# Down-sampling convolution on TensorE: the matmuls whose weights are half zero are narrowed to half-width column tiles and issued in pairs

A Trainium2 kernel in raw Bass, reviewed for correctness before it was run.

## The reference

~~~python
import numpy as np
import jax
import jax.numpy as jnp
def _softmax(x, axis=-1):
    return jax.nn.softmax(x, axis=axis)
def _gelu(x):
    return jax.nn.gelu(x, approximate=True)
def _silu(x):
    return jax.nn.silu(x)
def _sigmoid(x):
    return jax.nn.sigmoid(x)
def _layernorm(x, axis=-1, eps=1e-05):
    m = jnp.mean(x, axis=axis, keepdims=True)
    v = jnp.var(x, axis=axis, keepdims=True)
    return (x - m) / jnp.sqrt(v + eps)
def _scatter_add(tgt, idx, src, axis=0):
    return tgt.at[idx].add(src)
def _segment_sum(src, seg, n):
    return jax.ops.segment_sum(src, seg, n)
kernel_name = 'mk_conv_attn_hybrid_d2_conv_nhwc128_r4_d35eea'
def setup_inputs(seed: int=0):
    np.random.seed(seed)
    _w = jnp.asarray
    def _rec_inputs():
        import jax
        import jax.numpy as jnp
        _gk = jax.random.key(seed)
        x = 0.0001032 + 1 * jax.random.normal(jax.random.fold_in(_gk, 1), (16, 32, 32, 32), jnp.float32)
        return x
    x = _rec_inputs()
    def _L0_conv_setup():
        import jax, jax.numpy as jnp
        import numpy as np
        IN_SIZE = 32
        OUT_SIZE = 32
        FILTER_SIZE = 6
        UP_FACTOR = 2
        DN_FACTOR = 2
        SLOPE = 0.2
        GAIN = float(np.sqrt(2.0))
        def _firwin_kaiser(numtaps, cutoff, width, fs):
            nyq = 0.5 * fs
            atten = 2.285 * (numtaps - 1) * np.pi * (width / nyq) + 7.95
            if atten > 50:
                beta = 0.1102 * (atten - 8.7)
            elif atten > 21:
                beta = 0.5842 * (atten - 21) ** 0.4 + 0.07886 * (atten - 21)
            else:
                beta = 0.0
            c = cutoff / nyq
            alpha = 0.5 * (numtaps - 1)
            m = np.arange(numtaps) - alpha
            h = c * np.sinc(c * m)
            h *= np.kaiser(numtaps, beta)
            h /= h.sum()
            return h.astype(np.float32)
        def _make_filter(size, factor):
            taps = FILTER_SIZE * factor
            f1d = _firwin_kaiser(taps, size / 2.0001, size, size)
            f2d = np.outer(f1d, f1d)[None, None]
            return jnp.asarray(f2d, dtype=jnp.float32)
        def _conv_same(x, f):
            k = f.shape[-1]
            pl = (k - 1) // 2
            pr = k - 1 - pl
            return jax.lax.conv_general_dilated(x, f, (1, 1), [(pl, pr), (pl, pr)])
        key = jax.random.key(seed)
        x = jax.random.normal(key, (16, 32, IN_SIZE, IN_SIZE), dtype=jnp.float32)
        bias = jnp.zeros((1, 32, 1, 1), dtype=jnp.float32)
        up_filter = _make_filter(IN_SIZE, UP_FACTOR)
        dn_filter = _make_filter(OUT_SIZE, DN_FACTOR)
        return {'x': x, 'bias': bias, 'up_filter': up_filter, 'dn_filter': dn_filter}
    _L0_conv_all = _L0_conv_setup()
    _L0_conv_in = {k: v for k, v in _L0_conv_all.items() if k in ('bias', 'up_filter', 'dn_filter')}
    del _L0_conv_all
    def _L1_attn_setup():
        import jax, jax.numpy as jnp
        import numpy as np
        B, S, D = (4, 1024, 32)
        key = jax.random.key(seed)
        kx, kq, kk, kv = jax.random.split(key, 4)
        x = jax.random.normal(kx, (B, S, D), dtype=jnp.float32)
        Wq = jax.random.normal(kq, (D, D), dtype=jnp.float32) * (1.0 / np.sqrt(D))
        Wk = jax.random.normal(kk, (D, D), dtype=jnp.float32) * (1.0 / np.sqrt(D))
        Wv = jax.random.normal(kv, (D, D), dtype=jnp.float32) * (1.0 / np.sqrt(D))
        return {'x': x, 'Wq': Wq, 'Wk': Wk, 'Wv': Wv}
    _L1_attn_all = _L1_attn_setup()
    _L1_attn_in = {k: v for k, v in _L1_attn_all.items() if k in ('Wq', 'Wk', 'Wv')}
    del _L1_attn_all
    def _L1_ffn_setup():
        import jax, jax.numpy as jnp
        import numpy as np
        B, S, D, E, H, O, K = (128, 512, 32, 16, 128, 32, 8)
        key = jax.random.key(seed)
        k0, k1, k2, k3 = jax.random.split(key, 4)
        x = jax.random.normal(k0, (B, S, D), dtype=jnp.float32)
        gate_w = jax.random.normal(k1, (E, D), dtype=jnp.float32) * (1.0 / np.sqrt(D))
        gate_b = jnp.zeros((E,), dtype=jnp.float32)
        weight1 = jax.random.uniform(k2, (E, D + 1, H), dtype=jnp.float32, minval=-1.0, maxval=1.0) * (1.0 / np.sqrt(D + 1))
        weight2 = jax.random.uniform(k3, (E, H + 1, O), dtype=jnp.float32, minval=-1.0, maxval=1.0) * (1.0 / np.sqrt(H + 1))
        return {'x': x, 'gate_w': gate_w, 'gate_b': gate_b, 'weight1': weight1, 'weight2': weight2}
    _L1_ffn_all = _L1_ffn_setup()
    _L1_ffn_in = {k: v for k, v in _L1_ffn_all.items() if k in ('gate_w', 'gate_b', 'weight1', 'weight2')}
    del _L1_ffn_all
    return {'x': x, 'L0_conv_bias': _L0_conv_in['bias'], 'L0_conv_up_filter': _L0_conv_in['up_filter'], 'L0_conv_dn_filter': _L0_conv_in['dn_filter'], 'L1_attn_Wq': _L1_attn_in['Wq'], 'L1_attn_Wk': _L1_attn_in['Wk'], 'L1_attn_Wv': _L1_attn_in['Wv'], 'L1_ffn_gate_w': _L1_ffn_in['gate_w'], 'L1_ffn_gate_b': _L1_ffn_in['gate_b'], 'L1_ffn_weight1': _L1_ffn_in['weight1'], 'L1_ffn_weight2': _L1_ffn_in['weight2']}
def reference(x, L0_conv_bias, L0_conv_up_filter, L0_conv_dn_filter, L1_attn_Wq, L1_attn_Wk, L1_attn_Wv, L1_ffn_gate_w, L1_ffn_gate_b, L1_ffn_weight1, L1_ffn_weight2):
    import jax
    import jax.numpy as jnp
    def _L0_conv_ref(x, bias, up_filter, dn_filter):
        import jax, jax.numpy as jnp
        import numpy as np
        IN_SIZE = 32
        OUT_SIZE = 32
        FILTER_SIZE = 6
        UP_FACTOR = 2
        DN_FACTOR = 2
        SLOPE = 0.2
        GAIN = float(np.sqrt(2.0))
        def _firwin_kaiser(numtaps, cutoff, width, fs):
            nyq = 0.5 * fs
            atten = 2.285 * (numtaps - 1) * np.pi * (width / nyq) + 7.95
            if atten > 50:
                beta = 0.1102 * (atten - 8.7)
            elif atten > 21:
                beta = 0.5842 * (atten - 21) ** 0.4 + 0.07886 * (atten - 21)
            else:
                beta = 0.0
            c = cutoff / nyq
            alpha = 0.5 * (numtaps - 1)
            m = np.arange(numtaps) - alpha
            h = c * np.sinc(c * m)
            h *= np.kaiser(numtaps, beta)
            h /= h.sum()
            return h.astype(np.float32)
        def _make_filter(size, factor):
            taps = FILTER_SIZE * factor
            f1d = _firwin_kaiser(taps, size / 2.0001, size, size)
            f2d = np.outer(f1d, f1d)[None, None]
            return jnp.asarray(f2d, dtype=jnp.float32)
        def _conv_same(x, f):
            k = f.shape[-1]
            pl = (k - 1) // 2
            pr = k - 1 - pl
            return jax.lax.conv_general_dilated(x, f, (1, 1), [(pl, pr), (pl, pr)])
        B, C, H, W = x.shape
        x = x + bias
        x = x.reshape(B * C, 1, H, W)
        x = jnp.repeat(jnp.repeat(x, UP_FACTOR, axis=2), UP_FACTOR, axis=3)
        x = _conv_same(x, up_filter)
        x = jax.nn.leaky_relu(x, negative_slope=SLOPE) * GAIN
        x = _conv_same(x, dn_filter)
        x = x[:, :, ::DN_FACTOR, ::DN_FACTOR]
        return x.reshape(B, C, OUT_SIZE, OUT_SIZE)
    def _L1_attn_ref(x, Wq, Wk, Wv):
        import jax, jax.numpy as jnp
        import numpy as np
        B, S, D = (4, 1024, 32)
        b, s, d = x.shape
        q = jnp.einsum('bsd,ed->bse', x, Wq)
        k = jnp.einsum('bsd,ed->bse', x, Wk)
        v = jnp.einsum('bsd,ed->bse', x, Wv)
        scores = jnp.einsum('bqd,bkd->bqk', q, k) / jnp.sqrt(jnp.float32(d))
        causal = jnp.tril(jnp.ones((s, s), dtype=bool))
        scores = jnp.where(causal, scores, jnp.float32(-jnp.inf))
        weights = jax.nn.softmax(scores.astype(jnp.float32), axis=-1)
        out = jnp.einsum('bqk,bkd->bqd', weights, v)
        return out
    def _L1_ffn_ref(x, gate_w, gate_b, weight1, weight2):
        import jax, jax.numpy as jnp
        import numpy as np
        B, S, D, E, H, O, K = (128, 512, 32, 16, 128, 32, 8)
        Bn, Sn, Dn = x.shape
        logits = jnp.einsum('bsd,ed->bse', x, gate_w) + gate_b
        probs = jax.nn.softmax(logits, axis=1)
        vals, idx = jax.lax.top_k(probs.transpose(0, 2, 1), K)
        topv = vals.transpose(0, 2, 1)
        topi = idx.transpose(0, 2, 1)
        flat_idx = topi.reshape(Bn, K * E)
        gathered = jnp.take_along_axis(x, flat_idx[:, :, None], axis=1)
        gathered = gathered.reshape(Bn, K, E, Dn)
        pooled = jnp.einsum('bked,bke->bed', gathered, topv)
        ones = jnp.ones((E, Bn, 1), dtype=x.dtype)
        h = jnp.concatenate([pooled.transpose(1, 0, 2), ones], axis=-1)
        h = jax.nn.gelu(jnp.einsum('ebd,edh->ebh', h, weight1), approximate=False)
        h = jnp.concatenate([h, ones], axis=-1)
        out = jnp.einsum('ebh,eho->ebo', h, weight2)
        out = out.transpose(1, 0, 2)
        weighted = jnp.einsum('beo,bke->bkeo', out, topv).reshape(Bn, K * E, O)
        outputs = jnp.zeros((Bn, Sn, O), dtype=x.dtype)
        outputs = outputs.at[jnp.arange(Bn)[:, None], flat_idx].add(weighted)
        return outputs
    def _gn(v, G=32, eps=1e-05):
        B_, H_, W_, C_ = v.shape
        g = v.reshape(B_, H_, W_, G, C_ // G)
        m = jnp.mean(g, axis=(1, 2, 4), keepdims=True)
        s = jnp.var(g, axis=(1, 2, 4), keepdims=True)
        return ((g - m) / jnp.sqrt(s + eps)).reshape(v.shape)
    def _ln_c(v, eps=1e-06):
        m = jnp.mean(v, axis=-1, keepdims=True)
        s = jnp.var(v, axis=-1, keepdims=True)
        return (v - m) / jnp.sqrt(s + eps)
    def _ln_t(v, eps=1e-05):
        m = jnp.mean(v, axis=-1, keepdims=True)
        s = jnp.var(v, axis=-1, keepdims=True)
        return (v - m) / jnp.sqrt(s + eps)
    def _to_tokens(v):
        B_, H_, W_, C_ = v.shape
        return v.reshape(B_, H_ * W_, C_)
    def _from_tokens(t, like):
        return t.reshape(like.shape)
    x = x + _L0_conv_ref(_gn(x), L0_conv_bias, L0_conv_up_filter, L0_conv_dn_filter)
    t = _to_tokens(x)
    t = t + _L1_attn_ref(_ln_t(t), L1_attn_Wq, L1_attn_Wk, L1_attn_Wv)
    t = t + _L1_ffn_ref(_ln_t(t), L1_ffn_gate_w, L1_ffn_gate_b, L1_ffn_weight1, L1_ffn_weight2)
    x = _from_tokens(t, x)
    return x
_drawn_inputs = setup_inputs
def setup_inputs(seed=0):
    import zlib
    import numpy as np
    out = dict(_drawn_inputs(seed))
    spreads = {'L0_conv_bias': (0.0, 0.1), 'L1_ffn_gate_b': (0.0, 0.1)}
    factors = {'L1_ffn_gate_w': 8.0, 'L1_ffn_weight1': 8.0, 'L1_ffn_weight2': 8.0}
    for name, (base, spread) in spreads.items():
        noise = np.random.default_rng([zlib.crc32(name.encode()), seed]).standard_normal(out[name].shape)
        drawn = base * np.exp(spread * noise) if base else spread * noise
        out[name] = jnp.asarray(drawn.astype(out[name].dtype))
    for name, factor in factors.items():
        out[name] = (out[name] * factor).astype(out[name].dtype)
    return out
~~~

## The kernel before

This version passed the check below.

Parts that the change does not touch are left out, as marked.

~~~python
from contextlib import ExitStack
import numpy as np
import concourse.bass as bass
from concourse import mybir
F32 = mybir.dt.float32
F16 = mybir.dt.float16
BF16 = mybir.dt.bfloat16
ALU = mybir.AluOpType
ACT = mybir.ActivationFunctionType
X = mybir.AxisListType.X
B, H, W, C = 16, 32, 32, 32
S = H * W
P = 128
R = P // C
JW = W // R
BC = H * JW
GB = 4
G = B // GB
KT = S // P
HB = KT // R
PIECES = ((0, BC), (BC, GB * BC))
TAPS = 12
NS = 7
SPAN = NS + R - 1
AROWS = 2 * NS + 1
TROW = 128
UP_AT, DN_AT = 58, 57
EW = 2 * W + 1
E_ = 16
HID = 128
GE = GB * E_
TOP = 8
LAST_PAIR = (G - 1, 1)
PARTS = ((0, B - GB), (B - GB, B))
POOL_LOW = (0, 2, 3)
SLOT = 1024
BANK = 512
NEG = -1.0e30
SLOPE, GAIN = 0.2, float(np.sqrt(2.0))
EPS = 1e-5
UP_SCALE = DOWN_SCALE = 64.0
PACK = [[8], [7, 1], [6, 2], [5, 3], [4]]
NU = len(PACK)
def packed(u):
    at, out = 0, []
    for n in PACK[u]:
        out.append((n, at))
        at += n * P
    return out
UCOLS = [sum(p) * P for p in PACK]
UOFF = [sum(UCOLS[:u]) for u in range(NU)]
PCOLS = sum(UCOLS)
PLACE = {KT - n: UOFF[u] + at for u in range(NU) for n, at in packed(u)}
C_ID, C_Q, C_QREP, C_MASK, C_AVG, C_BD, C_BDE, C_HALF, C_SUM, C_ROW, C_COLS = 0, 128, 256, 384, 512, 640, 644, 648, 650, 652, 653
def constants():
    q = np.zeros((C, C), np.float64)
    for i in range(C - 1):
        q[:i + 1, i] = 1.0 / np.sqrt((i + 1.0) * (i + 2.0))
        q[i + 1, i] = -(i + 1.0) / np.sqrt((i + 1.0) * (i + 2.0))
    t = np.zeros((P, C_COLS), np.float32)
    t[:, C_ID:C_ID + P] = np.eye(P)
    t[:, C_Q:C_Q + P] = np.kron(np.eye(R), q)
    t[:C, C_QREP:C_QREP + P] = np.tile(q, (1, R))
    t[:, C_MASK:C_MASK + P] = np.triu(np.full((P, P), NEG), 1)
    t[:, C_AVG:C_AVG + P] = np.tile(np.eye(C), (R, R)) / R
    t[:, C_BD:C_BD + GB] = np.kron(np.eye(GB), np.ones((C, 1)))
    t[:GE, C_BDE:C_BDE + GB] = np.kron(np.eye(GB), np.ones((E_, 1)))
    t[:, C_HALF:C_HALF + 2] = np.kron(np.eye(2), np.ones((2 * C, 1)))
    t[C - 1::C, C_SUM:C_SUM + 2] = np.kron(np.eye(2), np.ones((2, 1)))
    t[3 * C + 1, C_ROW] = -1.0
    return t
def batch(ahead, name, *more):
    return lambda t: (name, t + ahead) + more if 0 <= t + ahead < B else None
def group(late, name, *more):
    return lambda t: (name, (t - late) // GB) + more if (t - late) % GB == 0 and 0 <= t - late < B else None
def once(step, name, n):
    return lambda t: (name, n) if t == step else None
FIRST = [("xT", 0), ("gn_mean", 0), ("gn_var", 0), ("U", 0), ("normalise", 0), ("image", 0), ("UU", 0), ("image_low", 0)]
STEP = [batch(4, "up"), once(-3, "xT", 2), batch(2, "z_rstd"), batch(1, "score", 0), batch(0, "prob", 1),
        once(-1, "image", 1), group(7, "select"), group(5, "mean", 1), batch(-1, "low", 4), batch(1, "score", 2),
        batch(0, "low", 0), once(-2, "gn_var", 1), group(6, "logit_max"), group(6, "logit_exp"), group(5, "dev", 1),
        batch(1, "score", 1), once(4, "image", 3), group(7, "route"), once(-2, "gn_mean", 2), batch(-1, "pv"),
        once(-6, "xT", 3), group(4, "mean", 0), batch(2, "split_z"), batch(0, "low", 1), once(3, "gn_var", 3),
        batch(1, "score", 3), once(3, "image_low", 2), batch(0, "prob", 2), batch(1, "score", 4), once(-2, "normalise", 1),
        batch(4, "leak"), batch(0, "prob", 3), once(3, "normalise", 3), once(-4, "dnT", 0), batch(1, "minus_max"),
        batch(3, "down"), once(-2, "small", 1), batch(1, "zV"), once(-1, "image_low", 1), group(7, "wT"), group(5, "uT"),
        batch(0, "low", 2), batch(2, "zK"), batch(0, "low", 3), once(-3, "gn_mean", 1), once(-3, "small", 0),
        once(-2, "small", 2), once(13, "w1", 0), once(-2, "gn_var", 2), once(0, "gn_mean", 3), group(4, "dev", 0),
        once(1, "normalise", 2), batch(1, "shift"), batch(0, "prob", 4), once(-5, "xT", 1), batch(4, "y_split"),
        once(18, "w1", 2), batch(3, "tok"), group(2, "proj", 0), batch(2, "yQ"), group(4, "proj", 1),
        once(5, "image_low", 3), group(5, "logits"), once(14, "w1", 1), group(7, "pool"), once(2, "image", 2),
        batch(1, "prob", 0)]
LAST = [("hidden", 0), ("dev", G - 1, 1), ("uT", G - 1), ("experts", 0), ("logits", G - 1), ("logit_max", G - 1), ("logit_exp", G - 1),
        ("turned", 0), ("select", G - 1), ("route", G - 1), ("scatter", 1), ("wT", G - 1), ("pool", G - 1), ("scatter", 2), ("hidden", 1),
        ("scatter", 0), ("experts", 1), ("turned", 1), ("scatter", G - 1)]
def schedule():
    events = list(FIRST)
    for t in range(-6, B + 4):
        for event in STEP:
            e = event(t)
            if e is not None and e not in LAST:
                events.append(e)
    return events + LAST
EVENTS = schedule()
ON_A = ("xT", "small", "dnT", "gn_mean", "gn_var", "proj", "score", "uT", "shift", "down", "wT", "pool", "yQ",
        "experts", "turned", "scatter")
ON_B = ("up", "prob", "logits", "pv", "tok", "zK", "zV", "hidden")
A = {e: n for n, e in enumerate(e for e in EVENTS if e[0] in ON_A)}
BU = {e: n for n, e in enumerate(e for e in EVENTS if e[0] in ON_B)}
BANKS = 4
ONE_BANK = ("gn_mean", "gn_var", "dnT", "shift", "down", "wT", "pool", "experts", "turned", "tok", "zK", "zV", "hidden")
def place(units):
    bank, user, out = 0, [None] * BANKS, {}
    for n, e in enumerate(units):
# ... lines 115 to 120 left out
        bank = (bank + size) % BANKS
    return out
def nth(*event):
    return [e for e in EVENTS if e[0] == event[0]].index(event) + 1
PLACES = {**place(A), **place(BU)}
LOWS = [(n, i) for n in range(B) for i in range(NU)]
def pool_takes(n, i):
    return i in POOL_LOW and n < B - 1
def hybrid_kernel(nc, x, bias, up_filter, dn_filter, Wq, Wk, Wv, gate_w, gate_b, weight1, weight2, out):
    def by_token(v):
        return v.rearrange("b h w c -> b (h w) c").rearrange("(g b) (a p r) c -> g p b a (r c)", g=G, a=2, r=R)
    x_tokens, out_tokens = by_token(x), by_token(out)
    cst_dram = nc.inline_tensor(constants(), name="shape_constants").ap()
    tables = nc.dram_tensor("filter_tables", (2, AROWS, TROW), F32, kind="Internal").ap()
    with ExitStack() as ctx:
        def sb(name, shape, dt=F32):
            return ctx.enter_context(nc.sbuf_tensor(name, shape, dt))
        def sem(name):
            return ctx.enter_context(nc.semaphore(name))
# ... lines 140 to 156 left out
        UU = sb("UU", [P, 2, SPAN, 2, 2 * W], F16)
        D = sb("D", [P, NS, C])
        D_parts = sb("D_parts", [P, 2, NS, C], F16)
        DD = sb("DD", [P, 2, SPAN, R, C], F16)
# ... lines 161 to 163 left out
        tF = sb("tF", [P, SLOT])
        sq_z = sb("sq_z", [P, BC])
        centred = sb("centred", [P, BC])
        zss = sb("zss", [P, KT])
        zrstd = sb("zrstd", [P, KT])
# ... lines 169 to 184 left out
        urstd = sb("urstd", [P, 2 * KT])
        sq_u = sb("sq_u", [P, 2 * BC])
        u = sb("u", [P, KT, P])
        lg = sb("lg", [GE, S])
# ... lines 189 to 208 left out
        BB = sb("BB", [P, 4, C], F16)
# ... lines 210 to 215 left out
        def early_part(rows, at, n, a):
            return early[0:rows, at:at + a * n].rearrange("p (a t) -> p a t", a=a)
        upE = early_part(P, 0, EW, AROWS)
        upD = early_part(P, 1024, 2 * W, AROWS)
        dnE = early_part(C, 2048, 2 * W, AROWS)
        U = early[:, 3072:3072 + NS * P].rearrange("p (m q t) -> p m q t", m=NS, q=2)
        U_parts = early[:, 4096:4096 + NS * P].bitcast(F16).rearrange("p (i m q t) -> p i m q t", i=2, m=NS, q=2)
        img = [[xin[:, i, :].bitcast(F16)[:, SLOT * j:SLOT * j + SLOT] for j in range(2)] for i in range(2)]
        y_parts = [[y[:, i, :].bitcast(F16)[:, SLOT * j:SLOT * j + SLOT] for j in range(2)] for i in range(2)]
        yflat = y[:, :, :].rearrange("p i n -> p (i n)")
        w1_sb = yflat[0:3 * C + 2].rearrange("p (e h) -> p e h", e=E_)
        w1_parts = positive[:, :].bitcast(F16)[0:3 * C + 2].rearrange("p (e h) -> p e h", e=E_)
        w2_sb = xin[:, 0, 0:E_ * C].rearrange("p (e c) -> p e c", e=E_)
        psA = ctx.enter_context(nc.psum_tensor("psA", [P, BANKS * BANK], F32))
        psB = ctx.enter_context(nc.psum_tensor("psB", [P, BANKS * BANK], F32))
        def slot(e):
            bank, size, _ = PLACES[e]
            return (psA if e in A else psB)[:, BANK * bank:BANK * (bank + size)]
        x_loaded = [sem(f"x_loaded{g}") for g in range(G)]
        cst_loaded = sem("cst_loaded")
# ... lines 236 to 279 left out
        def by_pairs(v, i):
            return v[:, 2 * BC * i:2 * BC * (i + 1)].rearrange("p (b k c) -> p b k c", b=2, k=KT)
        def per_token(v):
            return v.rearrange("p (b k) -> p b k", b=2).unsqueeze(3).broadcast_to([P, 2, KT, C])
        def pair_of_u(i):
            return u[:, :, 2 * C * i:2 * C * (i + 1)].rearrange("p k (b c) -> p b k c", b=2)
        def low_part(queue, engine, n, i):
            N, o = UCOLS[i], UOFF[i]
            queue.wait_ge(b_drained, BU["prob", n, i] + 1)
            return engine.tensor_tensor(Pp[:, n % 2, 1, o:o + N], e32[:, (NU * n + i) % 3, 0:N], Pp[:, n % 2, 0, o:o + N], ALU.subtract)
        def low_count(n, i):
            mine = [m for m in LOWS[:NU * n + i + 1] if pool_takes(*m) == pool_takes(n, i)]
            return (low_by_pool if pool_takes(n, i) else low_by_dve), len(mine)
        block = ctx.enter_context(nc.Block())
        @block.sync
# ... lines 295 to 324 left out
        def _(pool):
# ... lines 326 to 328 left out
            nc.gpsimd.memset(UU[:, :, :, :, :], 0.0).then_inc(fills_ready, 1)
            nc.gpsimd.memset(DD[:, :, :, :, :], 0.0).then_inc(fills_ready, 1)
            nc.gpsimd.memset(z32[:, :, :], 1.0).then_inc(fills_ready, 1)
            nc.gpsimd.memset(M4[:, :, :, :], 0.0).then_inc(fills_ready, 1)
            nc.gpsimd.memset(pooled[:, :, :], 1.0).then_inc(fills_ready, 1)
            pool.wait_ge(power_ready, 1)
            def inverse_root(v, n):
                return nc.gpsimd.tensor_tensor(v, v, power[:, 0:1].broadcast_to([P, n]), ALU.pow)
            def image_input(g):
                for i, (lo, hi) in enumerate(PIECES):
# ... lines 339 to 341 left out
                    v = x_all[:, g, lo:hi].rearrange("p (b h j) -> p b h j", h=H, j=JW)
                    shared = biasr[:, :].unsqueeze(1).unsqueeze(3).broadcast_to([P, (hi - lo) // BC, H, JW])
                    nc.gpsimd.tensor_tensor(v, v, shared, ALU.add).then_inc(xin_sum, 1)
            for e in EVENTS:
# ... lines 346 to 374 left out
        def _(act):
# ... lines 376 to 382 left out
            act.wait_ge(tables_stored, 16)
            up_src = bass.AP(tensor=tables.tensor, offset=0, ap=[[2, C], [TROW, AROWS], [1, EW]])
            dn_src = bass.AP(tensor=tables.tensor, offset=AROWS * TROW, ap=[[2, C], [TROW, AROWS], [1, 2 * W]])
            for b in range(R):
                act.dma_start(upE[C * b:C * b + C, :, :], up_src).then_inc(toeplitz_loaded, 16)
            act.dma_start(dnE[:, :, :], dn_src).then_inc(dn_toeplitz_loaded, 16)
            for e in EVENTS:
# ... lines 390 to 403 left out
                elif name == "tok":
                    g, b = n // GB, n % GB
                    nc.scalar.activation(t2_all[:, g, BC * b:BC * b + BC], slot(e)[:, 0:BC], ACT.Copy)
                    if n >= 1:
                        act.wait_ge(z_var, n)
                    nc.scalar.activation(sq_z[:, :], slot(e)[:, BC:2 * BC], ACT.Square).then_inc(z_squared, 1)
                    if n >= 1:
                        act.wait_ge(z_split, n)
                    nc.scalar.activation(centred[:, :], slot(e)[:, BC:2 * BC], ACT.Copy).then_inc(b_drained, 1)
                elif name == "zK":
                    src = slot(e).bitcast(F16)[:, 0:S].rearrange("p (a r q) -> p a r q", a=2, r=R)
# ... lines 415 to 422 left out
                elif name == "prob":
# ... lines 424 to 426 left out
                    N = UCOLS[e[2]]
# ... lines 428 to 452 left out
        def _(dve):
# ... lines 454 to 458 left out
            def blocks(n, m, like, first=C_BD):
                return cst[0:like, first:first + n].unsqueeze(2).broadcast_to([like, n, m])
            dve.wait_ge(filters_loaded, 48)
            nc.vector.tensor_copy(pads[:, 1, DN_AT:DN_AT + TAPS], dnrow[:, ::-1]).then_inc(dn_reversed, 1)
# ... lines 463 to 466 left out
            for e in EVENTS:
# ... lines 468 to 471 left out
                if name == "xT":
                    nc.vector.tensor_copy(xF_all[:, n, :], s).then_inc(a_drained, 1)
                    dve.wait_ge(a_drained, A[e] + 1)
                    for b in range(GB):
                        link(nc.vector.bn_stats(stats[:, :], xF_all[:, n, BC * b:BC * b + BC]))
                        ins = nc.vector.bn_aggr(mv[:, n, b, :], stats[:, :])
                        if b < GB - 1:
# ... lines 479 to 487 left out
                elif name == "normalise":
                    dve.wait_ge(g_rstd, nth("gn_var", n))
                    for b in range(GB):
                        r = slice(BC * b, BC * b + BC)
                        ins = nc.vector.tensor_scalar(x_all[:, n, r], xF_all[:, n, r], gmean[:, n, b:b + 1], grstd[:, n, b:b + 1],
                                                      ALU.subtract, ALU.mult)
# ... lines 494 to 505 left out
                elif name == "UU":
                    dve.wait_ge(fills_ready, 5)
                    dve.wait_ge(U_split, 2)
                    for r in range(R):
                        q = slice(C * r, C * r + C)
                        nc.vector.tensor_copy(UU[q, :, R - 1 - r:R - 1 - r + NS, :, :].rearrange("p i m q t -> p i (m q t)"),
                                              U_parts[q, :, :, :, :].rearrange("p i m q t -> p i (m q t)")).then_inc(UU_ready, 1)
# ... lines 513 to 532 left out
                elif name == "dnT":
# ... lines 534 to 537 left out
                    for r in range(R):
                        ins = nc.vector.tensor_copy(DD[:, :, r:r + NS, r, :], D_parts[:, :, :, :])
                    ins.then_inc(a_drained, 1)
                elif name == "y_split":
                    high, low = y_parts[n % 2]
                    dve.wait_ge(y_leaked, n + 1)
                    if n >= 2:
# ... lines 545 to 548 left out
                elif name == "down":
                    b = n % GB
                    nc.vector.scalar_tensor_tensor(out=tF[:, BC * b:BC * b + BC], in0=s[:, 0:BC], scalar=GAIN / DOWN_SCALE,
                                                   in1=xF_all[:, n // GB, BC * b:BC * b + BC], op0=ALU.mult, op1=ALU.add).then_inc(a_drained, 1)
                elif name == "z_rstd":
                    dve.wait_ge(z_squared, n + 1)
# ... lines 555 to 571 left out
                elif name == "score":
                    for k, (m, at) in enumerate(packed(e[2])):
                        ins = nc.vector.tensor_reduce(negmax[:, n % 2, m - 1:m], s[:, at:at + P * m], X, ALU.max, negate=True)
                    ins.then_inc(a_drained, 1)
                elif name == "minus_max":
# ... lines 577 to 579 left out
                    nc.vector.tensor_tensor(M4[:, :, 2:4, C - 1], v, M4[:, :, 0:2, C - 1], ALU.subtract).then_inc(max_ready, 1)
                elif name == "shift":
                    v = yQ[:, n % 3, :]
                    nc.vector.tensor_tensor(v, v, s.bitcast(F16)[:, 0:S], ALU.add).then_inc(a_drained, 1)
# ... lines 584 to 591 left out
                elif name == "mean":
                    dve.wait_ge(a_drained, A["proj", n, e[2]] + 1)
                    dve.wait_ge(b_drained, BU["tok", GB * n + 2 * e[2] + 1] + 1)
                    v = t2_all[:, n, 2 * BC * e[2]:2 * BC * (e[2] + 1)]
                    link(nc.vector.tensor_tensor(v, v, att[:, 2 * BC * e[2]:2 * BC * (e[2] + 1)], ALU.add))
                    link(nc.vector.tensor_reduce(nmean[:, e[2], :], v.rearrange("p (n c) -> p n c", c=C), X, ALU.add))
                    nc.vector.tensor_scalar(nmean[:, e[2], :], nmean[:, e[2], :], -1.0 / C, None, ALU.mult).then_inc(t2_mean, 1)
# ... lines 599 to 619 left out
                    nc.vector.tensor_scalar(ntop[:, :], top8[:, 0:1], -1.0, None, ALU.mult).then_inc(lg_max, 1)
                elif name == "select":
                    link(nc.vector.match_replace(rest[:, :], top8[:, :], lg[:, :], NEG))
                    dve.wait_ge(lg_exp, n + 1)
                    nc.vector.reciprocal(inverse[:, :], esum[:, :]).then_inc(inverse_ready, 1)
                elif name == "route":
                    dve.wait_ge(p_scaled, n + 1)
                    nc.vector.scalar_tensor_tensor(out=xF_all[0:GE, n, :], in0=rest[:, :], scalar=NEG, in1=probs[:, :],
                                                   op0=ALU.is_equal, op1=ALU.mult).then_inc(route_ready, 1)
                elif name == "w1":
                    if n == 0:
                        dve.wait_ge(ffn_loaded, 16 * 6)
                        nc.vector.tensor_copy(w1_parts, w1_sb).then_inc(w1_high, 1)
                    elif n == 1:
                        dve.wait_ge(w1_high, 1)
                        v = w1_parts[2 * C:3 * C]
                        nc.vector.tensor_tensor(v, w1_sb[2 * C:3 * C], v, ALU.subtract).then_inc(w1_split, 1)
                    else:
                        v = w1_parts[3 * C:3 * C + 2]
                        nc.vector.scalar_tensor_tensor(out=v, in0=v, scalar=cst[3 * C:3 * C + 2, C_ROW:C_ROW + 1], in1=w1_sb[3 * C:3 * C + 2],
                                                       op0=ALU.mult, op1=ALU.add).then_inc(w1_split, 1)
                elif name == "wT":
                    nc.vector.tensor_copy(wT[:, :, :].rearrange("p k n -> p (k n)"), s[:, 0:KT * GE]).then_inc(a_drained, 1)
                elif name == "pool":
                    for b in range(GB):
                        ins = nc.vector.tensor_copy(pooled32[:, :, b], s[C * b:C * b + C, E_ * b:E_ * b + E_])
                    ins.then_inc(a_drained, 1)
                    dve.wait_ge(a_drained, A["pool", n] + 1)
                    v = pooled[:, :, GB * n:GB * n + GB]
                    link(nc.vector.tensor_copy(v[0:C], pooled32[:, :, :]))
                    nc.vector.tensor_copy(v[2 * C:3 * C], pooled32[:, :, :]).then_inc(pooled_split, 1)
                    nc.vector.tensor_tensor(v[C:2 * C], pooled32[:, :, :], v[0:C], ALU.subtract).then_inc(pooled_split, 1)
                elif name == "experts":
                    first, last = PARTS[n]
                    if n == 0:
                        dve.wait_ge(w2bias_loaded, 16)
                    nc.vector.tensor_tensor(o2[:, first:last, :], s[0:C, E_ * first:E_ * last].rearrange("p (b e) -> p b e", e=E_),
                                            w2bias[:, :].unsqueeze(1).broadcast_to([C, last - first, E_]), ALU.add).then_inc(a_drained, 1)
                elif name == "turned":
                    groups = range(PARTS[n][0] // GB, PARTS[n][1] // GB)
                    for g in groups:
                        ins = nc.vector.tensor_tensor(obd[:, g, :, :], s[0:GE, C * g:C * g + C].unsqueeze(1).broadcast_to([GE, GB, C]),
                                                      blocks(GB, C, GE, C_BDE), ALU.mult)
                    ins.then_inc(a_drained, 1)
                elif name == "scatter":
                    for a in range(2):
                        tiles = slice(R * a, R * (a + 1))
                        if a == 0:
                            dve.wait_ge(half_filled, nth("scatter", n))
                        else:
                            dve.wait_ge(a_filled, A[e] + 1)
                        ins = nc.vector.tensor_tensor(x_all[:, n, :].rearrange("p (b k c) -> p k b c", b=GB, k=KT)[:, tiles],
                                                      s.rearrange("p (k b c) -> p k b c", b=GB, k=KT)[:, tiles],
                                                      t2_all[:, n, :].rearrange("p (b k c) -> p k b c", b=GB, k=KT)[:, tiles], ALU.add)
                        ins.then_inc(a_drained if a else half_ready, 1)
        @block.tensor
        def _(pe):
            def by_tile(v):
                w = v.rearrange("p (a q r) -> p a r q", a=2, r=R)
                return lambda k: w[:, k // R, k % R, :]
            def turn(s, src, idn, n=P):
                for k in range(KT):
                    ins = nc.tensor.transpose(s[:, n * k:n * k + n], src(k), idn)
                return ins
            def within(v, shift):
                return v.rearrange("p (h j) -> p h j", j=JW)[:, :, max(0, shift):JW + min(0, shift)]
            def convolve(out_cols, matrices):
                for i, (m, v, shift) in enumerate(sorted(matrices, key=lambda a: a[2] != 0)):
                    ins = nc.tensor.matmul(within(out_cols, -shift), m, within(v, shift), start=i == 0, stop=i == len(matrices) - 1)
                return ins
            def image_cols(n, k):
                at = BC * (n % GB) + P * k
                return tF[:, at:at + P]
            def pieces(first, last):
                cuts = [first] + [c for c in (BANK,) if first < c < last] + [last]
                return list(zip(cuts, cuts[1:]))
            pe.wait_ge(cst_loaded, 16)
            for e in EVENTS:
                name, n = e[0], e[1]
                if (e in A or e in BU) and PLACES[e][2] is not None:
                    pe.wait_ge(a_drained if e in A else b_drained, PLACES[e][2] + 1)
                s = slot(e) if e in A or e in BU else None
                if name == "xT":
                    pe.wait_ge(x_loaded[n], 16)
                    ins = turn(s, lambda k: x_all[:, n, P * k:P * k + P], ident)
                elif name == "gn_mean":
                    pe.wait_ge(stats_ready, nth("xT", n))
                    ins = nc.tensor.matmul(s[:, 0:GB], cst[:, C_AVG:C_AVG + P], mv[:, n, :, 0], start=True, stop=True)
                elif name == "gn_var":
                    pe.wait_ge(a_drained, A["gn_mean", n] + 1)
                    ins = nc.tensor.matmul(s[:, 0:GB], cst[:, C_AVG:C_AVG + P], gvar[:, n, :], start=True, stop=True)
                elif name == "small" and n == 0:
                    pe.wait_ge(proj_loaded, 16 * 11)
                    nc.tensor.matmul(s[0:C, 0:C], wv_sb[:, :], ident[0:C, 0:C], start=True, stop=True)
                    nc.tensor.matmul(s[0:C, P:P + C], wq_sb[:, :], wk_sb[:, :], start=True, stop=True)
                    ins = nc.tensor.matmul(s[:, BANK:BANK + E_], gw_sb[:, :, :], ident[0:E_, 0:E_], start=True, stop=True)
                elif name == "small" and n == 1:
                    pe.wait_ge(a_drained, A["small", 0] + 1)
                    nc.tensor.matmul(s[0:C, 0:C], A_sb[:, :], cst[0:C, C_Q:C_Q + C], start=True, stop=True)
                    ins = nc.tensor.matmul(s[:, BANK:BANK + C], cst[0:C, C_QREP:C_QREP + P], wvT[:, :], start=True, stop=True)
                elif name == "small":
                    pe.wait_ge(a_drained, A["small", 1] + 1)
                    ins = nc.tensor.matmul(s[:, 0:C], T1[:, :, :], cst[0:C, C_Q:C_Q + C], start=True, stop=True)
                elif name == "dnT":
                    pe.wait_ge(dn_toeplitz_loaded, 16)
                    rows = dnE.rearrange("p a t -> p (a t)")
                    for m in range(NS):
                        ins = nc.tensor.matmul(s[:, C * m:C * m + C], rows[:, 2 * W * (2 * m + 1):2 * W * (2 * m + 3)], ident[0:C, 0:C],
                                               start=True, stop=True)
                elif name == "up":
                    if n % GB <= 1:
                        pe.wait_ge(xin_ready, 2 * (n // GB) + 1 + n % GB)
                    if n == 0:
                        pe.wait_ge(UU_ready, R)
                    parts = [v[:, BC * (n % GB):BC * (n % GB) + BC] for v in img[n // GB % 2]]
                    for t in range(R):
                        ins = convolve(s[:, BC * t:BC * t + BC],
                                       [(UU[:, i, R * k - t + NS - 1, :, :], parts[j], k) for k in (-1, 0, 1) if 0 <= R * k - t + NS - 1 < SPAN
                                        for i, j in ((0, 0), (0, 1), (1, 0))])
                elif name == "down":
                    pe.wait_ge(y_ready, n + 1)
                    if n == 0:
                        pe.wait_ge(a_drained, A["dnT", 0] + 1)
                    ins = convolve(s[:, 0:BC], [(DD[:, i, R * k + t + 3, :, :], y_parts[n % 2][j][:, BC * t:BC * t + BC], k) for k in (-1, 0, 1)
                                                for t in range(R) if 0 <= R * k + t + 3 < SPAN for i, j in ((0, 0), (0, 1), (1, 0))])
                elif name == "tok":
                    pe.wait_ge(a_drained, A["down", n] + 1)
                    for k in range(HB):
                        nc.tensor.transpose(s[:, P * k:P * k + P], image_cols(n, k), ident)
                    for k in range(HB):
                        ins = nc.tensor.matmul(s[:, BC + P * k:BC + P * k + P], image_cols(n, k), cst[:, C_Q:C_Q + P], start=True, stop=True)
                elif name == "zK":
                    pe.wait_ge(z4_ready, n + 1)
                    if n == 0:
                        pe.wait_ge(masks_ready, 3)
                    ins = turn(s.bitcast(F16), lambda k: z4[:, n % 2, k, :, :], ident_h[:, :])
                elif name == "zV":
                    ins = turn(s.bitcast(F16), lambda k: zK[0:2 * C, n % 3, P * k:P * k + P], ident_h[0:2 * C, 0:2 * C], 2 * C)
                elif name == "yQ":
                    pe.wait_ge(b_drained, BU["zK", n] + 1)
                    if n == 0:
                        pe.wait_ge(a_drained, A["small", 2] + 1)
                    for i in range(2):
                        ins = nc.tensor.matmul(s[:, BANK * i:BANK * i + BANK], BB[:, :, :], zK[:, n % 3, BANK * i:BANK * i + BANK], start=True, stop=True)
                elif name == "score":
                    if e[2] == 0:
                        pe.wait_ge(a_drained, A["yQ", n] + 1)
                    for m, at in packed(e[2]):
                        for lo, hi in pieces(at, at + P * m):
                            diagonal = hi == at + P * m
                            ins = nc.tensor.matmul(s[:, lo:hi], yQ[:, n % 3, P * (m - 1):P * m], zK[:, n % 3, lo - at:hi - at],
                                                   start=True, stop=not diagonal)
                            if diagonal:
                                ins = nc.tensor.matmul(s[:, hi - P:hi], ident_b[:, :], mask_b[:, :], start=False, stop=True)
                elif name == "shift":
                    pe.wait_ge(max_ready, n + 1)
                    ins = turn(s.bitcast(F16), lambda k: M4[:, k, :, :], ident_h[:, :])
                elif name == "prob":
                    if e[2] == 0:
                        pe.wait_ge(a_drained, A["shift", n] + 1)
                    for m, at in packed(e[2]):
                        j = KT - m
                        for lo, hi in pieces(at, at + P * m):
                            diagonal = lo == at
                            ins = nc.tensor.matmul(s[:, lo:hi], zK[:, n % 3, P * j:P * j + P], yQ[:, n % 3, P * j + lo - at:P * j + hi - at],
                                                   start=True, stop=not diagonal)
                            if diagonal:
                                ins = nc.tensor.matmul(s[:, lo:lo + P], mask_b[:, :], ident_b[:, :], start=False, stop=True)
                elif name == "pv":
                    pe.wait_ge(b_drained, BU["zV", n] + 1)
                    waited = set()
                    for j in range(KT):
                        unit = next(u_ for u_ in range(NU) if KT - j in PACK[u_])
                        if unit not in waited:
                            waited.add(unit)
                            pe.wait_ge(*low_count(n, unit))
                        for i in range(2):
                            last = R * (i + 1) - 1
                            if j > last:
                                continue
                            q = max(P * j, BANK * i)
                            N = BANK * (i + 1) - q
                            o = PLACE[j] + q - P * j
                            for part in range(2):
                                ins = nc.tensor.matmul(s[0:2 * C, q:q + N], zV[:, n % 3, j, :], Pp[:, n % 2, part, o:o + N],
                                                       start=j == 0 and part == 0, stop=j == last and part == 1)
                elif name == "proj":
                    pe.wait_ge(b_drained, BU["pv", GB * n + 2 * e[2] + 1] + 1)
                    tile = by_tile(oT[:, e[2], :])
                    for k in range(KT):
                        ins = nc.tensor.matmul(s[:, P * k:P * k + 2 * C + 2], tile(k), V2[:, :], start=True, stop=True)
                elif name == "uT":
                    pe.wait_ge(u_ready, 2 * n + 2)
                    ins = turn(s, lambda k: u[:, k, :], ident)
                elif name == "logits":
                    pe.wait_ge(a_drained, A["uT", n] + 1)
                    for i in range(2):
                        ins = nc.tensor.matmul(s[0:GE, BANK * i:BANK * i + BANK], gateT[:, :, :], uT[:, BANK * i:BANK * i + BANK], start=True, stop=True)
                elif name == "wT":
                    pe.wait_ge(route_ready, n + 1)
                    ins = turn(s, by_tile(xF_all[0:GE, n, :]), ident[0:GE, 0:GE], GE)
                elif name == "pool":
                    pe.wait_ge(a_drained, A["wT", n] + 1)
                    for k in range(KT):
                        ins = nc.tensor.matmul(s[:, 0:GE], u[:, k, :], wT[:, k, :], start=k == 0, stop=k == KT - 1)
                elif name == "hidden":
                    first, last = PARTS[n]
# ... lines 827 to 829 left out
                    for x_ in range(E_):
                        ins = nc.tensor.matmul(s[:, B * x_ + first:B * x_ + last], w1_parts[:, x_, :], pooled[:, x_, first:last], start=True, stop=True)
                elif name == "experts":
                    first, last = PARTS[n]
                    pe.wait_ge(b_drained, BU["hidden", n] + 1)
                    sv = s[0:C, 0:B * E_].rearrange("p (b e) -> p e b", b=B)[:, :, first:last]
                    for x_ in range(E_):
                        ins = nc.tensor.matmul(sv[:, x_, :], w2_sb[:, x_, :], hid[:, x_, first:last], start=True, stop=True)
                elif name == "turned":
                    pe.wait_ge(a_drained, A["experts", n] + 1)
                    for g in range(PARTS[n][0] // GB, PARTS[n][1] // GB):
                        ins = nc.tensor.transpose(s[0:GE, C * g:C * g + C], o2[:, GB * g:GB * g + GB, :], ident[0:C, 0:C])
                elif name == "scatter":
                    pe.wait_ge(a_drained, A["turned", n // (G - 1)] + 1)
                    tile = by_tile(xF_all[0:GE, n, :])
                    for k in range(KT):
                        ins = nc.tensor.matmul(s[:, P * k:P * k + P], tile(k), obd[:, n, :, :], start=True, stop=True)
                        if k == R - 1:
                            ins.then_inc(half_filled, 1)
# ... lines 849 to 851 left out
_INS = ['x', 'L0_conv_bias', 'L0_conv_up_filter', 'L0_conv_dn_filter', 'L1_attn_Wq', 'L1_attn_Wk', 'L1_attn_Wv',
        'L1_ffn_gate_w', 'L1_ffn_gate_b', 'L1_ffn_weight1', 'L1_ffn_weight2']
_OUTS = [((16, 32, 32, 32), 'float32')]
def kernel(**inputs):
# ... lines 856 to 858 left out
    from concourse.bass_utils import run_bass_kernel_spmd as _run
    nc = _bacc.Bacc("TRN2", target_bir_lowering=False, num_devices=1)
    arrays, args = {}, []
    for name in _INS:
        a = _np.ascontiguousarray(inputs[name])
        arrays[f"in_{name}_dram"] = a
        args.append(nc.dram_tensor(f"in_{name}_dram", a.shape, _mybir.dt.from_np(a.dtype), kind="ExternalInput").ap())
    for i, (shape, dtype) in enumerate(_OUTS):
        dt = _mybir.dt.from_np(_np.dtype(dtype))
        args.append(nc.dram_tensor(f"out_{i}_dram", shape, dt, kind="ExternalOutput").ap())
    hybrid_kernel(nc, *args)
    r = _run(nc, [arrays], core_ids=[0])
    return r.results[0]["out_0_dram"]
~~~

## The change

The down convolution adds ten (t, k) Toeplitz terms, each as three fp16 split products, into one PSUM bank. Four of those terms have weight blocks that are zero for half of the output partitions. The new code issues these four as 64-column matmuls on the half that is non-zero, and pairs a low half with a high half so that the two can share the array. The six other terms stay full width and run first, so that the first matmul opens the whole output.

~~~diff
--- before.py
+++ after.py
@@ -32,8 +32,10 @@
 TOP = 8
 LAST_PAIR = (G - 1, 1)
 PARTS = ((0, B - GB), (B - GB, B))
 POOL_LOW = (0, 2, 3)
+PRODUCTS = ((0, 0), (0, 1), (1, 0))
+LOW, HIGH = slice(0, P // 2), slice(P // 2, P)
 SLOT = 1024
 BANK = 512
 NEG = -1.0e30
 SLOPE, GAIN = 0.2, float(np.sqrt(2.0))
@@ -686,8 +688,10 @@
             def convolve(out_cols, matrices):
                 for i, (m, v, shift) in enumerate(sorted(matrices, key=lambda a: a[2] != 0)):
                     ins = nc.tensor.matmul(within(out_cols, -shift), m, within(v, shift), start=i == 0, stop=i == len(matrices) - 1)
                 return ins
+            def partial(out_cols, m, v, shift, start=False, stop=False):
+                return nc.tensor.matmul(within(out_cols, -shift), m, within(v, shift), start=start, stop=stop, skip_group_check=True)
             def image_cols(n, k):
                 at = BC * (n % GB) + P * k
                 return tF[:, at:at + P]
             def pieces(first, last):
@@ -739,10 +743,17 @@
                 elif name == "down":
                     pe.wait_ge(y_ready, n + 1)
                     if n == 0:
                         pe.wait_ge(a_drained, A["dnT", 0] + 1)
-                    ins = convolve(s[:, 0:BC], [(DD[:, i, R * k + t + 3, :, :], y_parts[n % 2][j][:, BC * t:BC * t + BC], k) for k in (-1, 0, 1)
-                                                for t in range(R) if 0 <= R * k + t + 3 < SPAN for i, j in ((0, 0), (0, 1), (1, 0))])
+                    for t, k in ((0, 0), (1, 0), (2, 0), (3, 0), (0, 1), (3, -1)):
+                        for i, j in PRODUCTS:
+                            partial(s[:, 0:BC], DD[:, i, R * k + t + 3, :, :], y_parts[n % 2][j][:, BC * t:BC * t + BC], k,
+                                    start=(t, k, i, j) == (0, 0, 0, 0))
+                    for i, j in PRODUCTS:
+                        for pair in (((2, -1, LOW), (1, 1, HIGH)), ((1, -1, LOW), (2, 1, HIGH))):
+                            for t, k, half in pair:
+                                ins = partial(s[half, 0:BC], DD[:, i, R * k + t + 3, half.start // C:half.stop // C, :],
+                                              y_parts[n % 2][j][:, BC * t:BC * t + BC], k, stop=(i, j) == PRODUCTS[-1])
                 elif name == "tok":
                     pe.wait_ge(a_drained, A["down", n] + 1)
                     for k in range(HB):
                         nc.tensor.transpose(s[:, P * k:P * k + P], image_cols(n, k), ident)
~~~

## The check

The check is the build for the chip, then a run in the instruction-level simulator with its race detector on. The run must end, and the outputs must be finite and agree with the reference within bounds. The ways it can end:

A. it passes
B. a data race: two accesses to the same memory (SBUF, PSUM or DRAM) that nothing orders, a PSUM bank conflict among them
C. a semaphore race: a wait that different increments can meet, or an increment or clear that is not ordered with a wait and can change what the wait sees
D. deadlock or hang: instructions wait on each other for ever, whether the build finds the cycle, the simulator stops, or the run times out
E. NaN or inf turns up in an output or on the way
F. wrong values: finite, but they differ from the reference by more than the check allows
G. a read of memory that was never written or still holds another tile's data, or an access out of bounds
H. the build refuses the kernel: no space, an operand or instruction that the hardware rules do not allow, or a check of the builder such as low-precision accumulation
I. the chip stops the program with an error

## The review, before the run

**Term coverage.** `SPAN` is 10 and the weight index is `R * k + t + 3`. The old filter kept k=-1 with t=1,2,3 (indices 0,1,2), k=0 with t=0..3 (3..6), and k=1 with t=0,1,2 (7,8,9). The new full list (0,0),(1,0),(2,0),(3,0),(0,1),(3,-1) gives 3,4,5,6,7,2. The halves give 1 and 8, then 0 and 9. All ten indices appear once per product, and `PRODUCTS` equals the old `((0, 0), (0, 1), (1, 0))`.

**Are the dropped halves really zero?** `DD` is memset to 0.0. Then `DD[:, :, r:r + NS, r, :]` is filled for r=0..3, so index d holds data only where 0 <= d-r < 7.
- Index 0 has r=0, and index 1 has r=0,1. Both lie in partitions 0-63.
- Index 8 has r=2,3, and index 9 has r=3. Both lie in 64-127.
- Index 2 reaches r=2 and index 7 starts at r=1, so these two rightly stay full.

`half.start // C:half.stop // C` is 0:2 for `LOW` and 2:4 for `HIGH`. This matches output row r*C+c and `s[half, 0:BC]`.

**Shapes.** The half weight is [128, 2, 32], so M=64. The output is [64, 32, 7] and the moving operand is [128, 32, 7]. `within(out_cols, -shift)` and `within(v, shift)` are used as in `convolve`. All 128 weight rows start at partition 0. The outputs start at 0 or 64, which are legal column tile positions for a 64-wide tile.

**Accumulation bits.** Only `(t, k, i, j) == (0, 0, 0, 0)` has start. It is the first matmul issued, is unshifted, and writes all 256 columns on all four quadrants. Every later matmul has start False and adds onto set bits. No half matmul has start, so no partial sum is cleared. "down" is in `ONE_BANK`, so no other group is open in its bank.

**Stop flags.** With product (1,0), each half is stopped and then written once more. The Trainium skill's "PSUM — Partial Sum Buffer" page says the last-matmul flag has no effect, so the second write still adds. Both halves receive a stop, and no quadrant is left open. Shifted columns without a stop are not new: the old last matmul also had k=1. `skip_group_check=True` covers the stop-then-add order and the change of partition range.

**PSUM conflicts inside TensorE.** The paired halves share a bank but write quadrants 0-1 and 2-3. The same page allows different column tiles in one bank. The bad case is different row tiles, and here every matmul uses all 128 rows.

**Completion.** `ins` ends as the last `HIGH` matmul, so the event still has one instruction to carry its increment. The skill's "TensorE: Matmul & The Clock Gate" page says matmuls finish in program order even when tiles overlap. That increment therefore also covers the last `LOW` matmul, for the DVE read of `s[:, 0:BC]` and for the reuse of `y_parts[n % 2]`.

**Waits.** `y_ready, n + 1`, the first-trip wait on `A["dnT", 0] + 1`, and the bank-release wait ahead of the chain are all unchanged. `A`, `BU` and `PLACES` do not change, so all counts hold over the 16 trips. The dnT wait covers the `DD` copies through their last increment.

**Names.** `partial` follows `within`. `LOW`, `HIGH` and `PRODUCTS` are module constants, and no visible line rebinds them.

**Numerics.** Only the fp32 order of the sum changes, and the removed products were exact zeros. A change near 1e-7 could matter only at a near tie between the 8th and 9th logit, which is very unlikely.

**Least trusted place.** The half-width `partial` call: it is the first matmul in the visible code with an output that starts at partition 64, and `partial` is the first helper to use `skip_group_check`. A builder rule on tile positions, or group tracking in the simulator, would show there. No stated rule is broken.

A 0.86, B 0.03, C 0.01, D 0.01, E 0.01, F 0.03, G 0.01, H 0.03, I 0.01

Forecast: A

## The result

The version passed the check. It also gave the right result on a Trainium2 chip.

## An earlier try

An earlier version of this change failed with a data race:

~~~text
PsumBankConflict: PSUM bank conflict (core 0): PE WRITE(psB) and the earlier PE WRITE(psB) both use PSUM bank 4, partitions 0-31, and nothing orders them: the earlier instruction is PE instruction #45 and engine PE is only synchronized with PE instructions through #10. PSUM collision: two Tensor Engine matmuls from different row tiles (stationary operands at SBUF partitions 64 and 0, tiling mode 64x128) write the same PSUM bank quadrant (partitions 0-127 and 0-127) without ordering. The PE array runs different row tiles of one tiling mode concurrently; on trn2 this is NRT error 1004 (PSUM_COLLISION) at 4 or more fp32 columns per matmul and silently wrong sums at 1-2 columns. Order the two with a semaphore wait, or put them on different banks. (neuron-cc's scheduler fences such pairs, in a pass concourse does not run; Tile serializes the accesses to each PSUM bank.)
Prior Instruction I-2273 :  PE Matmult out=[dt.float32@psB_set+257:[[2048, 128], [8, 32], [1, 7]]] in=[dt.float16@xin_set+262144:[[4096, 64], [8, 32], [1, 7]], dt.float16@UU_set+163968:[[2560, 64], [1, 128]]] start_tensor_calc=False stop_tensor_calc=False tile_size=(64, 128) tile_position=(64, 0) 
[cut]
~~~

From that version to this one:

~~~diff
--- before.py
+++ after.py
@@ -679,18 +679,22 @@
             def by_tile(v):
                 w = v.rearrange("p (a q r) -> p a r q", a=2, r=R)
                 return lambda k: w[:, k // R, k % R, :]
             def turn(s, src, idn, n=P):
                 for k in range(KT):
                     ins = nc.tensor.transpose(s[:, n * k:n * k + n], src(k), idn)
                 return ins
             def within(v, shift):
                 return v.rearrange("p (h j) -> p h j", j=JW)[:, :, max(0, shift):JW + min(0, shift)]
+            def convolve(out_cols, matrices):
+                for i, (m, v, shift) in enumerate(sorted(matrices, key=lambda a: a[2] != 0)):
+                    ins = nc.tensor.matmul(within(out_cols, -shift), m, within(v, shift), start=i == 0, stop=i == len(matrices) - 1)
+                return ins
             def partial(out_cols, m, v, shift, start=False, stop=False):
                 return nc.tensor.matmul(within(out_cols, -shift), m, within(v, shift), start=start, stop=stop, skip_group_check=True)
             def image_cols(n, k):
                 at = BC * (n % GB) + P * k
                 return tF[:, at:at + P]
             def pieces(first, last):
                 cuts = [first] + [c for c in (BANK,) if first < c < last] + [last]
                 return list(zip(cuts, cuts[1:]))
             pe.wait_ge(cst_loaded, 16)
@@ -726,27 +730,22 @@
                     for m in range(NS):
                         ins = nc.tensor.matmul(s[:, C * m:C * m + C], rows[:, 2 * W * (2 * m + 1):2 * W * (2 * m + 3)], ident[0:C, 0:C],
                                                start=True, stop=True)
                 elif name == "up":
                     if n % GB <= 1:
                         pe.wait_ge(xin_ready, 2 * (n // GB) + 1 + n % GB)
                     if n == 0:
                         pe.wait_ge(UU_ready, R)
                     parts = [v[:, BC * (n % GB):BC * (n % GB) + BC] for v in img[n // GB % 2]]
-                    for t, k in ((0, 0), (0, -1), (1, 0), (2, 0), (3, 0), (3, 1)):
-                        for i, j in PRODUCTS:
-                            partial(s[:, BC * t:BC * t + BC], UU[:, i, R * k - t + NS - 1, :, :], parts[j], k,
-                                    start=t % 2 == 0 and k == 0 and (i, j) == (0, 0))
-                    for i, j in PRODUCTS:
-                        for pair in (((1, -1, HIGH), (2, 1, LOW)), ((1, 1, LOW), (2, -1, HIGH))):
-                            for t, k, half in pair:
-                                ins = partial(s[:, BC * t:BC * t + BC], UU[half, i, R * k - t + NS - 1, :, :], parts[j][half], k,
-                                              stop=(i, j) == PRODUCTS[-1])
+                    for t in range(R):
+                        ins = convolve(s[:, BC * t:BC * t + BC],
+                                       [(UU[:, i, R * k - t + NS - 1, :, :], parts[j], k) for k in (-1, 0, 1) if 0 <= R * k - t + NS - 1 < SPAN
+                                        for i, j in ((0, 0), (0, 1), (1, 0))])
                 elif name == "down":
                     pe.wait_ge(y_ready, n + 1)
                     if n == 0:
                         pe.wait_ge(a_drained, A["dnT", 0] + 1)
                     for t, k in ((0, 0), (1, 0), (2, 0), (3, 0), (0, 1), (3, -1)):
                         for i, j in PRODUCTS:
                             partial(s[:, 0:BC], DD[:, i, R * k + t + 3, :, :], y_parts[n % 2][j][:, BC * t:BC * t + BC], k,
                                     start=(t, k, i, j) == (0, 0, 0, 0))
                     for i, j in PRODUCTS:
~~~

## Which parts matter

Each of these was run through the same check:

- the change without its part at lines 743 to 744 (from `ins = convolve(s[:, 0:BC], [(DD[:, i, R * k + t + 3, :, :], y_parts[n `) of the kernel before: passed the check

## Why

The version holds because it narrows matmuls only along the output partitions. The earlier try decides this. It held the same half-width issue in "down", and it also narrowed the "up" convolution, and it failed with a PSUM bank conflict. Restoring `convolve` in "up" was the only functional change from that try to this version.

**Where the zeros lie.** `UU[q, :, R - 1 - r:R - 1 - r + NS, :, :]` places its four shifted copies on partitions, so the zero halves of `UU` are contraction rows. Skipping them means `UU[half, ...]` with `parts[j][half]`, which gives matmuls of 64 rows that start at partition 0 or 64. Those are two row tiles, and both write all 128 output partitions.

`DD[:, :, r:r + NS, r, :]` places its copies in the free dimension of the weights, so its zero halves are output columns. Skipping them gives matmuls of all 128 rows whose outputs are `s[half, 0:BC]`. Those are two column tiles, and they write partitions 0-63 and 64-127.

**The conflict in the earlier try.** The prior instruction writes at `psB_set+257`, which is 256·1 + 1, so t=1 and k=-1. It reads `UU_set+163968`, which is 64·2560 + 128, so partition 64 and weight index 1. This is `(1, -1, HIGH)` in the first product. By the code, the next half-row matmul into that bank is `(1, 1, LOW)`, from row tile 0; its own line in the report is cut. The tool says that row tiles of one tiling mode run concurrently, so program order on TensorE did not order the two.

In the new "down", a `LOW` and a `HIGH` matmul share no quadrant. Two matmuls on the same half use the same tile. Every matmul in "down", the full-width ones too, has its stationary operand at partition 0, so the conflict described by the tool, between different row tiles, has no pair to apply to.

**The sums.** Index d of `DD` holds data for r only where 0 <= d-r < 7.
- Indices 0 and 1 reach only r=0 and r=0,1, so `LOW` keeps all their data.
- Indices 8 and 9 reach only r=2,3 and r=3, so `HIGH` does.
- Index 2 reaches r=0,1,2 and index 7 reaches r=1,2,3, so both stay full width as (3,-1) and (0,1).

Swapping the halves, or narrowing index 2 or 7, would have dropped non-zero taps (not run). Whether the values would then leave the bounds is not shown: narrowing index 2 to `LOW` or index 7 to `HIGH` drops just an end tap of the filter, which the Kaiser window makes very small.

**The accumulation.** One matmul has start, `(t, k, i, j) == (0, 0, 0, 0)`. It is full width and unshifted, and it comes first. A start on a later half matmul would clear the written bits of its two quadrants and lose part of the sum. If a half matmul opened the chain as the only start, the other two quadrants would add onto old contents wherever an earlier matmul had left their written bits set. Neither slip was run.

**Completion.** `ins` ends as the last `HIGH` matmul. The DVE read in "down" then depends on matmuls finishing in issue order, which the Trainium skill's page "TensorE: Matmul & The Clock Gate" states also for overlapping tiles.

**What is not settled.** The run that left out lines 743 to 744 keeps the old down convolution and only adds unused names, so it says nothing about the halves. No run shows whether `skip_group_check=True` is needed, or whether the early stop on each half matters. Nothing shown gives a time, so the gain from pairing is unknown.

## On a chip

A simulator pass alone leaves open whether two column tiles that write one bank at the same moment behave on silicon as modelled. The result states that this version gave the right result on a Trainium2 chip. The skill page "PSUM — Partial Sum Buffer" also allows different column tiles to write disjoint partitions of one bank at the same time, and between two TensorE writes the collision it warns of is one of different row tiles. Nothing shown points to a gap in correctness on the chip.

## The review in hindsight

The forecast was right. The deciding step was "The bad case is different row tiles, and here every matmul uses all 128 rows." That is exactly the line between this version and the earlier try, whose report names stationary operands at partitions 64 and 0.

The list of which r reaches which index was the other necessary step. It shows why the terms at indices 0, 1, 8 and 9 may be narrowed to a half and why those at indices 2 and 7 may not.

The review could have added why the same idea does not carry over to "up", where the zero halves of `UU` lie on contraction partitions. The change did not touch "up", so this is no flaw. Its least trusted place, the first output at partition 64 with `skip_group_check`, turned out to be accepted by both the build and the simulator.

## What to carry to other kernels

When a matmul is narrowed to skip zero weights, first find whether the zeros lie in contraction rows or in output columns. Halves of the contraction become different row tiles that write the same PSUM quadrants and may run concurrently, so they need a wait or an explicit drain between them, or separate banks. Halves of the output become column tiles; before they share a bank, check that their output partitions fall in disjoint 32-partition quadrants. Then check each narrowed block against the code that fills it, and check that the matmul with start comes first and covers every quadrant that the later ones write.
